# A change to a kernel

A Trainium2 kernel in Tile for eight cores. Each change is traced through the code before it is run; then its result is given, and at the end why.

## The inputs

From the reference program:

~~~python
kernel_name = 'mk_conv_seq_d2_conv_nchw256_57440d'
~~~

The reference program's inputs, by name, type and shape, before any split over the cores:

~~~text
x: bfloat16 [4, 256, 64, 64]
L0_conv_q_weight: bfloat16 [32, 256]
L0_conv_k_weight: bfloat16 [32, 256]
L0_conv_v_weight: bfloat16 [256, 256]
L0_conv_gamma: bfloat16 [1]
L1_conv_wf: bfloat16 [32, 256]
L1_conv_bf: bfloat16 [32]
L1_conv_wg: bfloat16 [32, 256]
L1_conv_bg: bfloat16 [32]
L1_conv_wh: bfloat16 [32, 256]
L1_conv_bh: bfloat16 [32]
L1_conv_wv: bfloat16 [256, 32]
L1_conv_bv: bfloat16 [256]
L1_conv_gamma: bfloat16 [1]
~~~

## The kernel

This version passes the check below.

~~~python
import concourse.bass as bass
import concourse.tile as tile
from concourse import mybir
from concourse.masks import make_identity
from concourse.libnrt import (
    PhysicalAddress,
    get_dma_mask_from_physical,
    logical_to_physical_core_id,
)
F32 = mybir.dt.float32
BF16 = mybir.dt.bfloat16
F16 = mybir.dt.float16
AF = mybir.ActivationFunctionType
OP = mybir.AluOpType
AX = mybir.AxisListType
ET = mybir.EngineType
HALF = 2048
QC = 256
NCH = HALF // QC
MS = 4096.0
PIECE = 512
def input_shard_spec():
    return {"x": (("core_a", "core_b"), None, None, None)}
def kernel(tc, ins, outs):
    nc = tc.nc
    out = outs[0].rearrange("b (t p) h w -> p b t (h w)", p=128)
    x = ins["x"].rearrange("b (t p) h w -> p (b t) (h w)", p=128)
    import contextlib
    with contextlib.ExitStack() as es:
        const = es.enter_context(tc.sbuf_pool(name="const", bufs=1))
        work = es.enter_context(tc.sbuf_pool(name="work", bufs=2))
        ppool = es.enter_context(tc.sbuf_pool(name="pp", bufs=4))
        ps_s = es.enter_context(tc.psum_pool(name="ps_s", bufs=2))
        ps_a = es.enter_context(tc.psum_pool(name="ps_a", bufs=1))
        ps_m = es.enter_context(tc.psum_pool(name="ps_m", bufs=2))
        pid = nc.sync.partition_id()
        half = pid % 2
        xsb = const.tile([128, 2, 2 * HALF], BF16, name="xsb")
        qk_nat = const.tile([64, 256], BF16, name="qk_nat")
        fgh_nat = const.tile([96, 256], BF16, name="fgh_nat")
        wv_nat = const.tile([128, 2, 256], BF16, name="wv_nat")
        wv1_nat = const.tile([128, 2, 32], BF16, name="wv1_nat")
        nc.scalar.dma_start(out=qk_nat[0:32], in_=ins["L0_conv_q_weight"][:, :])
        nc.scalar.dma_start(out=qk_nat[32:64], in_=ins["L0_conv_k_weight"][:, :])
        nc.scalar.dma_start(
            out=wv_nat[:],
            in_=ins["L0_conv_v_weight"][:, :].rearrange("(t p) c -> p t c", p=128),
        )
        for i, w in enumerate(["wf", "wg", "wh"]):
            nc.scalar.dma_start(
                out=fgh_nat[32 * i : 32 * i + 32], in_=ins["L1_conv_" + w][:, :]
            )
        nc.scalar.dma_start(
            out=wv1_nat[:],
            in_=ins["L1_conv_wv"][:, :].rearrange("(t p) c -> p t c", p=128),
        )
        for h, off in ((0, half * HALF), (1, (1 - half) * HALF)):
            for j in range(2):
                nc.sync.dma_start(
                    out=xsb[:, :, h * HALF + j * 1024 : h * HALF + (j + 1) * 1024],
                    in_=x[:, :, bass.ds(off + j * 1024, 1024)],
                )
        gam0 = const.tile([128, 1], BF16, name="gam0")
        gam1 = const.tile([128, 1], BF16, name="gam1")
        nc.gpsimd.dma_start(
            out=gam0[:], in_=ins["L0_conv_gamma"][:].unsqueeze(0).to_broadcast([128, 1])
        )
        nc.gpsimd.dma_start(
            out=gam1[:], in_=ins["L1_conv_gamma"][:].unsqueeze(0).to_broadcast([128, 1])
        )
        bcol = const.tile([128, 4], BF16, name="bcol")
        nc.gpsimd.memset(bcol[:], 0.0)
        nc.gpsimd.dma_start(out=bcol[0:32, 0:1], in_=ins["L1_conv_bf"][:].unsqueeze(1))
        nc.gpsimd.dma_start(out=bcol[64:96, 0:1], in_=ins["L1_conv_bf"][:].unsqueeze(1))
        nc.gpsimd.dma_start(out=bcol[0:32, 1:2], in_=ins["L1_conv_bg"][:].unsqueeze(1))
        nc.gpsimd.dma_start(out=bcol[0:32, 2:3], in_=ins["L1_conv_bh"][:].unsqueeze(1))
        bv_row = const.tile([1, 256], BF16, name="bv_row")
        nc.gpsimd.dma_start(out=bv_row[:], in_=ins["L1_conv_bv"][:].unsqueeze(0))
        identb = const.tile([128, 128], BF16, name="identb")
        identh = const.tile([128, 128], F16, name="identh")
        make_identity(nc, identb[:])
        make_identity(nc, identh[:])
        gam = const.tile([128, 2], F32, name="gam")
        nc.vector.tensor_copy(gam[:, 0:1], gam0[:])
        nc.vector.tensor_copy(gam[:, 1:2], gam1[:])
        bias = const.tile([128, 3], F32, name="bias")
        nc.vector.tensor_copy(bias[:, 0:2], bcol[:, 0:2])
        nc.vector.memset(bias[:, 2:3], 0.0)
        nc.vector.memset(bias[32:33, 1:3], MS)
        nc.vector.memset(bias[96:97, 2:3], MS)
        bh = const.tile([32, 1], BF16, name="bh")
        nc.vector.tensor_copy(bh[:], bcol[0:32, 2:3])
        wq = const.tile([128, 2, 128], BF16, name="wq")
        wk = const.tile([128, 2, 192], BF16, name="wk")
        wf = const.tile([128, 2, 128], BF16, name="wf")
        wg = const.tile([128, 2, 128], BF16, name="wg")
        wh = const.tile([128, 2, 32], BF16, name="wh")
        wvT = const.tile([128, 2, 256], BF16, name="wvT")
        wv1 = const.tile([33, 256], F16, name="wv1")
        wv1b = const.tile([32, 256], BF16, name="wv1b")
        for t in (wq, wk, wf, wg):
            nc.gpsimd.memset(t[:], 0.0)
        pt = ps_m.tile([128, 2, 64], BF16, name="pt", tag="ms")
        for c in range(2):
            nc.tensor.transpose(pt[:, c, :], qk_nat[:, c * 128 : c * 128 + 128], identb[0:64, 0:64])
        nc.vector.tensor_copy(wq[:, :, 0:32], pt[:, :, 0:32])
        nc.vector.tensor_copy(wq[:, :, 64:96], pt[:, :, 0:32])
        nc.vector.tensor_copy(wk[:, :, 64:96], pt[:, :, 32:64])
        pt = ps_m.tile([128, 2, 256], BF16, name="pt", tag="ms")
        for c in range(2):
            for o in range(2):
                nc.tensor.transpose(
                    pt[:, c, o * 128 : o * 128 + 128],
                    wv_nat[:, o, c * 128 : c * 128 + 128],
                    identb[:],
                )
        nc.vector.tensor_copy(wvT[:], pt[:])
        qa = const.tile([128, HALF], F16, name="qa")
        ka = const.tile([128, HALF], F16, name="ka")
        va = const.tile([128, 32, 258], F16, name="va")
        nc.gpsimd.memset(va[:, :, 256:257], 1.0)
        for j in range(4):
            pq = ps_m.tile([128, 512], F32, name="pq", tag="ms")
            for c in range(2):
                nc.tensor.matmul(
                    pq[:], wq[:, c, :], xsb[:, c, j * 512 : j * 512 + 512],
                    start=(c == 0), stop=(c == 1),
                )
            nc.vector.tensor_copy(qa[:, j * 512 : j * 512 + 512], pq[:])
            pk = ps_m.tile([128, 512], F32, name="pk", tag="ms")
            for h in range(2):
                for c in range(2):
                    nc.tensor.matmul(
                        pk[:],
                        wk[:, c, 64:192] if h == 0 else wk[:, c, 0:128],
                        xsb[:, c, h * HALF + j * 512 : h * HALF + j * 512 + 512],
                        start=(h == 0 and c == 0), stop=(h == 1 and c == 1),
                    )
            nc.scalar.activation(
                ka[:, j * 512 : j * 512 + 512], pk[:], AF.Identity, bias=bias[:, 2:3]
            )
        vorder = [t for j in range(16) for t in (j, 16 + j)]
        for i in range(16):
            pv = ps_m.tile([128, 2, 256], F32, name="pv", tag="ms")
            t0, t1 = vorder[2 * i], vorder[2 * i + 1]
            for k, t in enumerate((t0, t1)):
                for c in range(2):
                    nc.tensor.matmul(
                        pv[:, k, :], xsb[:, c, t * 128 : t * 128 + 128], wvT[:, c, :],
                        start=(c == 0), stop=(c == 1),
                    )
            eng = nc.vector.tensor_copy if i % 2 else nc.scalar.copy
            eng(va[:, bass.ds(t0, 2, step=16), 0:256], pv[:])
        pt = ps_m.tile([128, 2, 96], BF16, name="pt", tag="ms")
        for c in range(2):
            nc.tensor.transpose(pt[:, c, :], fgh_nat[:, c * 128 : c * 128 + 128], identb[0:96, 0:96])
        nc.vector.tensor_copy(wf[:, :, 0:32], pt[:, :, 0:32])
        nc.vector.tensor_copy(wf[:, :, 64:96], pt[:, :, 0:32])
        nc.vector.tensor_copy(wg[:, :, 0:32], pt[:, :, 32:64])
        nc.vector.tensor_copy(wh[:], pt[:, :, 64:96])
        pt = ps_m.tile([32, 256], BF16, name="pt", tag="ms")
        for c in range(2):
            nc.tensor.transpose(pt[:, c * 128 : c * 128 + 128], wv1_nat[:, c, :], identb[:])
        nc.vector.tensor_copy(wv1[0:32, :], pt[:])
        nc.vector.tensor_copy(wv1b[:], pt[:])
        pb = ps_m.tile([1, 256], F32, name="pb", tag="ms")
        nc.tensor.matmul(pb[:], bh[:], wv1b[:], start=True, stop=True)
        nc.vector.tensor_tensor(wv1[32:33, :], pb[:], bv_row[:], OP.add)
        fa = const.tile([128, HALF], F16, name="fa")
        ga = const.tile([128, HALF], F16, name="ga")
        ha = const.tile([128, 32, 34], F16, name="ha")
        y16 = const.tile([128, 2, HALF], F16, name="y16")
        mcol = [const.tile([128, 2, 128], F16, name=f"mcol{i}") for i in range(2)]
        for t in mcol:
            nc.gpsimd.memset(t[:], 0.0)
        nc.gpsimd.memset(ga[64:128, :], 0.0)
        nc.gpsimd.memset(ga[96:97, :], MS)
        nc.gpsimd.memset(ha[:, :, 32:34], 1.0)
        gbuf = const.tile([128, 4, 8, 2, PIECE], BF16, name="gbuf")
        def max_pass(qt, kt, c):
            mc = mcol[c % 2]
            for t in range(2):
                q0 = (2 * c + t) * 128
                mx = work.tile([128, 8], F32, name="mx", tag="mx", bufs=4)
                for j in range(4):
                    for r in range(2):
                        pm = ps_m.tile([128, 512], F32, name="pm", tag="ms")
                        nc.tensor.matmul(
                            pm[:],
                            qt[64 * r : 64 * r + 64, q0 : q0 + 128],
                            kt[64 * r : 64 * r + 64, j * 512 : j * 512 + 512],
                            start=True, stop=True,
                        )
                        nc.vector.reduce_max(mx[:, 2 * j + r : 2 * j + r + 1], pm[:], axis=AX.X)
                mm = work.tile([128, 1], F32, name="mm", tag="mm", bufs=4)
                nc.vector.reduce_max(mm[:], mx[:], axis=AX.X)
                nc.vector.tensor_scalar(
                    mc[:, t, bass.ds(32, 2, step=64)],
                    mm[:].to_broadcast([128, 2]),
                    -1.0 / MS, None, OP.mult,
                )
            pr = ps_m.tile([128, 2, 128], F16, name="pr", tag="ms")
            for t in range(2):
                nc.tensor.transpose(pr[:, t, :], mc[:, t, :], identh[:])
            for r in (32, 96):
                nc.vector.tensor_copy(
                    qt[r : r + 1, c * QC : c * QC + QC],
                    pr[r : r + 1, :, :].rearrange("p a b -> p (a b)"),
                )
        def attend(qt, kt, vt, nv, c):
            acc = [ps_a.tile([128, nv], F32, name=f"acc{t}", tag=f"acc{t}") for t in range(2)]
            for j in range(8):
                s = ps_s.tile([128, 2, 2, QC], F32, name="s", tag="s")
                for jj in range(2):
                    for r in range(2):
                        k0 = (2 * j + jj) * 128
                        nc.tensor.matmul(
                            s[:, r, jj, :],
                            kt[64 * r : 64 * r + 64, k0 : k0 + 128],
                            qt[64 * r : 64 * r + 64, c * QC : c * QC + QC],
                            start=True, stop=True,
                        )
                p = ppool.tile([128, 2, 2, QC], BF16, name="p", tag="p")
                nc.scalar.activation(p[:], s[:], AF.Exp)
                for r in range(2):
                    for jj in range(2):
                        kk = 16 * r + 2 * j + jj
                        for t in range(2):
                            nc.tensor.matmul(
                                acc[t][:],
                                p[:, r, jj, t * 128 : t * 128 + 128],
                                vt[:, kk, 0:nv],
                                start=(j == 0 and r == 0 and jj == 0),
                                stop=(j == 7 and r == 1 and jj == 1),
                            )
            return acc
        chips = [list(range(8))]
        with tc.collective(
            replica_groups=chips,
            shared_outs=[ga[:], ha[:], gbuf[:]],
            sems=6,
        ) as cc:
            xs, outsem = cc.sems[0:2], cc.sems[2:6]
            for c in range(NCH):
                max_pass(qa, ka, c)
                acc = attend(qa, ka, va, 257, c)
                pT = ps_m.tile([128, 2, QC], F16, name="pT", tag="ms")
                for t in range(2):
                    rc = work.tile([128, 1], F32, name="rc", tag="rc", bufs=4)
                    nc.vector.reciprocal(rc[:], acc[t][:, 256:257])
                    o = work.tile([128, 256], F16, name="o", tag="o", bufs=4)
                    nc.vector.tensor_scalar(
                        o[:], acc[t][:, 0:256], rc[:], gam[:, 0:1], OP.mult, OP.mult
                    )
                    for h in range(2):
                        nc.tensor.transpose(
                            pT[:, h, t * 128 : t * 128 + 128], o[:, h * 128 : h * 128 + 128], identh[:]
                        )
                cs = slice(c * QC, c * QC + QC)
                nc.vector.tensor_tensor(y16[:, :, cs], pT[:], xsb[:, :, cs], OP.add)
                pf = ps_m.tile([128, 2, QC], F32, name="pf", tag="ms")
                for w, k in ((wf, 0), (wg, 1)):
                    for h in range(2):
                        nc.tensor.matmul(
                            pf[:, k, :], w[:, h, :], y16[:, h, cs], start=(h == 0), stop=(h == 1)
                        )
                nc.vector.tensor_scalar(fa[:, cs], pf[:, 0, :], bias[:, 0:1], None, OP.add)
                nc.vector.tensor_scalar(ga[0:64, cs], pf[0:64, 1, :], bias[0:64, 1:2], None, OP.add)
                ph = ps_m.tile([128, 2, 32], F32, name="ph", tag="ms")
                for t in range(2):
                    for h in range(2):
                        q0 = c * QC + t * 128
                        nc.tensor.matmul(
                            ph[:, t, :], y16[:, h, q0 : q0 + 128], wh[:, h, :],
                            start=(h == 0), stop=(h == 1),
                        )
                nc.vector.tensor_copy(ha[:, 2 * c : 2 * c + 2, 0:32], ph[:])
                if c in (3, 7):
                    i = c // 4
                    gs = slice(i * 1024, i * 1024 + 1024)
                    for arm in tc.SwitchCoreId([ET.Pool], n=128):
                        me = arm.pa
                        to = PhysicalAddress.from_phys(me.phys ^ 1)
                        mask = get_dma_mask_from_physical(me.phys, me.phys ^ 1)
                        kw = dict(pid=to.pnc, routing_id=to.rid, dma_engine_mask=mask)
                        cc.remote_dma(ga[64:96, gs], ga[0:32, gs], remote_sem=xs[i], **kw)
                        cc.remote_dma(
                            ha[:, 16 + 8 * i : 24 + 8 * i, :].rearrange("p a b -> p (a b)"),
                            ha[:, 8 * i : 8 * i + 8, :].rearrange("p a b -> p (a b)"),
                            remote_sem=xs[i], **kw,
                        )
                    cc.wait_inc(xs[i], 32, acquire=[ga[64:96, gs], ha[:, 16 + 8 * i : 24 + 8 * i, :]])
            for c in range(NCH):
                max_pass(fa, ga, c)
                acc = attend(fa, ga, ha, 33, c)
                cs = slice(c * QC, c * QC + QC)
                if c % 2 == 0:
                    ot = work.tile([128, 2, PIECE], BF16, name="ot", tag="ot", bufs=2)
                px = ps_m.tile([33, QC], F16, name="px", tag="ms")
                for t in range(2):
                    rc = work.tile([128, 1], F32, name="rc", tag="rc", bufs=4)
                    nc.vector.reciprocal(rc[:], acc[t][:, 32:33])
                    o = work.tile([128, 33], F16, name="o1", tag="o1", bufs=4)
                    nc.vector.tensor_scalar(o[:], acc[t][:], rc[:], gam[:, 1:2], OP.mult, OP.mult)
                    nc.tensor.transpose(px[:, t * 128 : t * 128 + 128], o[:], identh[:])
                x0 = work.tile([33, QC], F16, name="x0", tag="x0")
                nc.vector.tensor_copy(x0[:], px[:])
                po = ps_m.tile([128, 2, QC], F32, name="po", tag="ms")
                for h in range(2):
                    nc.tensor.matmul(
                        po[:, h, :], wv1[:, h * 128 : h * 128 + 128], x0[:], start=True, stop=True
                    )
                o0 = (c % 2) * QC
                nc.vector.tensor_tensor(ot[:, :, o0 : o0 + QC], po[:], y16[:, :, cs], OP.add)
                if c % 2 == 1:
                    i = c // 2
                    nc.sync.dma_start(out=out[:, 0, :, i * PIECE : i * PIECE + PIECE], in_=ot[:])
                    for arm in tc.SwitchCoreId([ET.Pool, ET.SP], n=256):
                        lg, node = arm.logical, arm.node_id_4
                        root = logical_to_physical_core_id(lg - lg % 8, node)
                        if lg % 8 == 0:
                            cc.wait_inc(
                                outsem[i],
                                sum(
                                    get_dma_mask_from_physical(
                                        logical_to_physical_core_id(lg + r, node), root
                                    ).bit_count()
                                    for r in range(1, 8)
                                ),
                                acquire=[gbuf[:, i]],
                            )
                            for r in range(1, 8):
                                n0 = (r % 2) * HALF + i * PIECE
                                nc.sync.dma_start(
                                    out=out[:, r // 2, :, n0 : n0 + PIECE], in_=gbuf[:, i, r]
                                )
                        else:
                            to = PhysicalAddress.from_phys(root)
                            cc.remote_dma(
                                gbuf[:, i, lg % 8].rearrange("p a b -> p (a b)"),
                                ot[:].rearrange("p a b -> p (a b)"),
                                remote_sem=outsem[i],
                                pid=to.pnc, routing_id=to.rid,
                                dma_engine_mask=get_dma_mask_from_physical(arm.pa.phys, root),
                            )
~~~

## The check

Each version is built for the chip and then run in the instruction-level simulator with its race detector on. The run must end, and the outputs must be finite and agree with the reference within bounds. A version can fail by a data race, a semaphore race, a deadlock, NaN or inf, wrong values, a read of memory that it has not written, or a refusal by the build. The simulator fills memory that was never written with NaN and refuses most reads of bytes that still belong to an earlier tile. Tile gives a tile its slot at its first write; tiles of one tag take their slots in the order in which the code first writes them, while other ready work may be reordered; a deadlock over slots is found when the kernel is built. The race detector takes semaphore waits and drains, with what follows from them, as order. Queue order serves between TensorE's matmuls and transposes, except in the row-tile case below; on another engine it does not order a compute instruction's write after an earlier compute instruction's read, whatever the distance. It also counts as data races, when nothing orders them, two engines on one PSUM bank and 32-partition quadrant, reads included; two matmuls from different row tiles of one tiling mode into one bank and quadrant; and two Pool instructions in which different Q7 cores both read or both write the same 16 partitions, the cores being counted from each operand's start partition. A wait on an engine's compute instruction covers its earlier compute instructions. Most reads of SBUF or PSUM bytes last written under another tensor's name are refused, padding included.

## Change 1, to the kernel above

~~~diff
--- before.py
+++ after.py
@@ -90,6 +90,11 @@
         nc.vector.memset(bias[96:97, 2:3], MS)
         bh = const.tile([32, 1], BF16, name="bh")
         nc.vector.tensor_copy(bh[:], bcol[0:32, 2:3])
+        flag_i = const.tile([1, 1], mybir.dt.int32, name="flag_i")
+        ident1 = const.tile([128, 128], F32, name="ident1")
+        nc.vector.tensor_copy(ident1[:], identb[:])
+        ones = const.tile([128, 1], BF16, name="ones")
+        nc.vector.memset(ones[:], 1.0)
         wq = const.tile([128, 2, 128], BF16, name="wq")
         wk = const.tile([128, 2, 192], BF16, name="wk")
         wf = const.tile([128, 2, 128], BF16, name="wf")
@@ -98,107 +103,138 @@
         wvT = const.tile([128, 2, 256], BF16, name="wvT")
         wv1 = const.tile([33, 256], F16, name="wv1")
         wv1b = const.tile([32, 256], BF16, name="wv1b")
-        for t in (wq, wk, wf, wg):
-            nc.gpsimd.memset(t[:], 0.0)
-        pt = ps_m.tile([128, 2, 64], BF16, name="pt", tag="ms")
-        for c in range(2):
-            nc.tensor.transpose(pt[:, c, :], qk_nat[:, c * 128 : c * 128 + 128], identb[0:64, 0:64])
-        nc.vector.tensor_copy(wq[:, :, 0:32], pt[:, :, 0:32])
-        nc.vector.tensor_copy(wq[:, :, 64:96], pt[:, :, 0:32])
-        nc.vector.tensor_copy(wk[:, :, 64:96], pt[:, :, 32:64])
-        pt = ps_m.tile([128, 2, 256], BF16, name="pt", tag="ms")
-        for c in range(2):
-            for o in range(2):
-                nc.tensor.transpose(
-                    pt[:, c, o * 128 : o * 128 + 128],
-                    wv_nat[:, o, c * 128 : c * 128 + 128],
-                    identb[:],
-                )
-        nc.vector.tensor_copy(wvT[:], pt[:])
         qa = const.tile([128, HALF], F16, name="qa")
         ka = const.tile([128, HALF], F16, name="ka")
+        sq = const.tile([128, 2, HALF], BF16, name="sq")
         va = const.tile([128, 32, 258], F16, name="va")
-        nc.gpsimd.memset(va[:, :, 256:257], 1.0)
-        for j in range(4):
-            pq = ps_m.tile([128, 512], F32, name="pq", tag="ms")
-            for c in range(2):
-                nc.tensor.matmul(
-                    pq[:], wq[:, c, :], xsb[:, c, j * 512 : j * 512 + 512],
-                    start=(c == 0), stop=(c == 1),
-                )
-            nc.vector.tensor_copy(qa[:, j * 512 : j * 512 + 512], pq[:])
-            pk = ps_m.tile([128, 512], F32, name="pk", tag="ms")
-            for h in range(2):
-                for c in range(2):
-                    nc.tensor.matmul(
-                        pk[:],
-                        wk[:, c, 64:192] if h == 0 else wk[:, c, 0:128],
-                        xsb[:, c, h * HALF + j * 512 : h * HALF + j * 512 + 512],
-                        start=(h == 0 and c == 0), stop=(h == 1 and c == 1),
-                    )
-            nc.scalar.activation(
-                ka[:, j * 512 : j * 512 + 512], pk[:], AF.Identity, bias=bias[:, 2:3]
-            )
-        vorder = [t for j in range(16) for t in (j, 16 + j)]
-        for i in range(16):
-            pv = ps_m.tile([128, 2, 256], F32, name="pv", tag="ms")
-            t0, t1 = vorder[2 * i], vorder[2 * i + 1]
-            for k, t in enumerate((t0, t1)):
-                for c in range(2):
-                    nc.tensor.matmul(
-                        pv[:, k, :], xsb[:, c, t * 128 : t * 128 + 128], wvT[:, c, :],
-                        start=(c == 0), stop=(c == 1),
-                    )
-            eng = nc.vector.tensor_copy if i % 2 else nc.scalar.copy
-            eng(va[:, bass.ds(t0, 2, step=16), 0:256], pv[:])
-        pt = ps_m.tile([128, 2, 96], BF16, name="pt", tag="ms")
-        for c in range(2):
-            nc.tensor.transpose(pt[:, c, :], fgh_nat[:, c * 128 : c * 128 + 128], identb[0:96, 0:96])
-        nc.vector.tensor_copy(wf[:, :, 0:32], pt[:, :, 0:32])
-        nc.vector.tensor_copy(wf[:, :, 64:96], pt[:, :, 0:32])
-        nc.vector.tensor_copy(wg[:, :, 0:32], pt[:, :, 32:64])
-        nc.vector.tensor_copy(wh[:], pt[:, :, 64:96])
-        pt = ps_m.tile([32, 256], BF16, name="pt", tag="ms")
-        for c in range(2):
-            nc.tensor.transpose(pt[:, c * 128 : c * 128 + 128], wv1_nat[:, c, :], identb[:])
-        nc.vector.tensor_copy(wv1[0:32, :], pt[:])
-        nc.vector.tensor_copy(wv1b[:], pt[:])
-        pb = ps_m.tile([1, 256], F32, name="pb", tag="ms")
-        nc.tensor.matmul(pb[:], bh[:], wv1b[:], start=True, stop=True)
-        nc.vector.tensor_tensor(wv1[32:33, :], pb[:], bv_row[:], OP.add)
         fa = const.tile([128, HALF], F16, name="fa")
         ga = const.tile([128, HALF], F16, name="ga")
         ha = const.tile([128, 32, 34], F16, name="ha")
         y16 = const.tile([128, 2, HALF], F16, name="y16")
+        mxall = const.tile([128, 16, 8], F32, name="mxall")
+        mx0 = const.tile([128, 16, 8], F32, name="mx0")
         mcol = [const.tile([128, 2, 128], F16, name=f"mcol{i}") for i in range(2)]
+        gbuf = const.tile([128, 4, 8, 2, PIECE], BF16, name="gbuf")
+        for t in (wq, wk, wf, wg):
+            nc.vector.memset(t[:], 0.0)
+        nc.gpsimd.memset(va[:, :, 256:257], 1.0)
         for t in mcol:
             nc.gpsimd.memset(t[:], 0.0)
         nc.gpsimd.memset(ga[64:128, :], 0.0)
         nc.gpsimd.memset(ga[96:97, :], MS)
         nc.gpsimd.memset(ha[:, :, 32:34], 1.0)
-        gbuf = const.tile([128, 4, 8, 2, PIECE], BF16, name="gbuf")
-        def max_pass(qt, kt, c):
+        def clamp_copy(eng, dst, src):
+            eng(dst, src)
+        def wt_qk():
+            pt = ps_m.tile([128, 2, 64], BF16, name="pt", tag="ms")
+            for c in range(2):
+                nc.tensor.transpose(
+                    pt[:, c, :], qk_nat[:, c * 128 : c * 128 + 128], identb[0:64, 0:64]
+                )
+            nc.vector.tensor_copy(wq[:, :, 0:32], pt[:, :, 0:32])
+            nc.vector.tensor_copy(wq[:, :, 64:96], pt[:, :, 0:32])
+            nc.vector.tensor_copy(wk[:, :, 64:96], pt[:, :, 32:64])
+        def wt_v():
+            pt = ps_m.tile([128, 2, 256], BF16, name="pt", tag="ms")
+            for c in range(2):
+                for o in range(2):
+                    nc.tensor.transpose(
+                        pt[:, c, o * 128 : o * 128 + 128],
+                        wv_nat[:, o, c * 128 : c * 128 + 128],
+                        identb[:],
+                    )
+            nc.vector.tensor_copy(wvT[:], pt[:])
+        def wt_l1():
+            pt = ps_m.tile([128, 2, 96], BF16, name="pt", tag="ms")
+            for c in range(2):
+                nc.tensor.transpose(
+                    pt[:, c, :], fgh_nat[:, c * 128 : c * 128 + 128], identb[0:96, 0:96]
+                )
+            nc.vector.tensor_copy(wf[:, :, 0:32], pt[:, :, 0:32])
+            nc.vector.tensor_copy(wf[:, :, 64:96], pt[:, :, 0:32])
+            nc.vector.tensor_copy(wg[:, :, 0:32], pt[:, :, 32:64])
+            nc.vector.tensor_copy(wh[:], pt[:, :, 64:96])
+            pt = ps_m.tile([32, 256], BF16, name="pt", tag="ms")
+            for c in range(2):
+                nc.tensor.transpose(pt[:, c * 128 : c * 128 + 128], wv1_nat[:, c, :], identb[:])
+            nc.vector.tensor_copy(wv1[0:32, :], pt[:])
+            nc.vector.tensor_copy(wv1b[:], pt[:])
+            pb = ps_m.tile([1, 256], F32, name="pb", tag="ms")
+            nc.tensor.matmul(pb[:], bh[:], wv1b[:], start=True, stop=True)
+            nc.vector.tensor_tensor(wv1[32:33, :], pb[:], bv_row[:], OP.add)
+        def proj_q(j):
+            js = slice(j * 512, j * 512 + 512)
+            pq = ps_s.tile([128, 512], F32, name="pq", tag="s")
+            for c in range(2):
+                nc.tensor.matmul(pq[:], wq[:, c, :], xsb[:, c, js], start=(c == 0), stop=(c == 1))
+            nc.vector.tensor_copy(qa[:, js], pq[:])
+            nc.vector.tensor_tensor(sq[:, 0, js], qa[:, js], qa[:, js], OP.mult)
+        def proj_k(j):
+            js = slice(j * 512, j * 512 + 512)
+            pk = ps_s.tile([128, 512], F32, name="pk", tag="s")
+            for h in range(2):
+                for c in range(2):
+                    nc.tensor.matmul(
+                        pk[:],
+                        wk[:, c, 64:192] if h == 0 else wk[:, c, 0:128],
+                        xsb[:, c, h * HALF + j * 512 : h * HALF + j * 512 + 512],
+                        start=(h == 0 and c == 0), stop=(h == 1 and c == 1),
+                    )
+            nc.scalar.activation(ka[:, js], pk[:], AF.Identity, bias=bias[:, 2:3])
+            nc.vector.tensor_tensor(sq[:, 1, js], ka[:, js], ka[:, js], OP.mult)
+        vorder = [t for j in range(16) for t in (j, 16 + j)]
+        def proj_v(i):
+            pv = ps_m.tile([128, 2, 256], F32, name="pv", tag="ms")
+            t0, t1 = vorder[2 * i], vorder[2 * i + 1]
+            for k, t in enumerate((t0, t1)):
+                for c in range(2):
+                    nc.tensor.matmul(
+                        pv[:, k, :], xsb[:, c, t * 128 : t * 128 + 128], wvT[:, c, :],
+                        start=(c == 0), stop=(c == 1),
+                    )
+            eng = nc.vector.tensor_copy if i % 2 else nc.scalar.copy
+            eng(va[:, bass.ds(t0, 2, step=16), 0:256], pv[:])
+        def norms1():
+            pn = ps_a.tile([128, 3, 16], F32, name="pn", tag="acc0")
+            for t in range(16):
+                ts = slice(t * 128, t * 128 + 128)
+                for k, (a, r) in enumerate(((0, 0), (1, 0), (1, 64))):
+                    nc.tensor.matmul(
+                        pn[:, k, t : t + 1], sq[r : r + 32, a, ts], ones[r : r + 32, :],
+                        start=True, stop=True,
+                    )
+            nm = work.tile([128, 2], F32, name="nm")
+            nc.vector.reduce_max(nm[:, 0:1], pn[:, 0, :], axis=AX.X)
+            nc.vector.tensor_reduce(nm[:, 1:2], pn[:, 1:3, :], AX.XY, OP.max)
+            return nm
+        def norms2(nm):
+            pr = ps_a.tile([1, 2, 128], F32, name="prn", tag="acc1")
+            for k in range(2):
+                nc.tensor.transpose(pr[:, k, :], nm[:, k : k + 1], ident1[:])
+            n2 = work.tile([1, 2], F32, name="n2")
+            nc.vector.reduce_max(n2[:], pr[:], axis=AX.X)
+            fl = work.tile([1, 1], F32, name="fl")
+            nc.vector.tensor_tensor(fl[:], n2[:, 0:1], n2[:, 1:2], OP.mult)
+            nc.vector.tensor_scalar(flag_i[:], fl[:], 3600.0, None, OP.is_gt)
+        def max_unit(qt, kt, mx, t, jk):
+            for r in range(2):
+                pm = ps_m.tile([128, 512], F32, name="pm", tag="ms")
+                nc.tensor.matmul(
+                    pm[:],
+                    qt[64 * r : 64 * r + 64, t * 128 : t * 128 + 128],
+                    kt[64 * r : 64 * r + 64, jk * 512 : jk * 512 + 512],
+                    start=True, stop=True,
+                )
+                nc.vector.reduce_max(mx[:, t, 2 * jk + r : 2 * jk + r + 1], pm[:], axis=AX.X)
+        def max_rows(qt, mx, c):
             mc = mcol[c % 2]
-            for t in range(2):
-                q0 = (2 * c + t) * 128
-                mx = work.tile([128, 8], F32, name="mx", tag="mx", bufs=4)
-                for j in range(4):
-                    for r in range(2):
-                        pm = ps_m.tile([128, 512], F32, name="pm", tag="ms")
-                        nc.tensor.matmul(
-                            pm[:],
-                            qt[64 * r : 64 * r + 64, q0 : q0 + 128],
-                            kt[64 * r : 64 * r + 64, j * 512 : j * 512 + 512],
-                            start=True, stop=True,
-                        )
-                        nc.vector.reduce_max(mx[:, 2 * j + r : 2 * j + r + 1], pm[:], axis=AX.X)
-                mm = work.tile([128, 1], F32, name="mm", tag="mm", bufs=4)
-                nc.vector.reduce_max(mm[:], mx[:], axis=AX.X)
-                nc.vector.tensor_scalar(
-                    mc[:, t, bass.ds(32, 2, step=64)],
-                    mm[:].to_broadcast([128, 2]),
-                    -1.0 / MS, None, OP.mult,
-                )
+            mm = work.tile([128, 2], F32, name="mm", tag="mm", bufs=2)
+            nc.vector.reduce_max(mm[:], mx[:, 2 * c : 2 * c + 2, :], axis=AX.X)
+            nc.vector.tensor_scalar(
+                mc[:, :, bass.ds(32, 2, step=64)],
+                mm[:].unsqueeze(2).to_broadcast([128, 2, 2]),
+                -1.0 / MS, None, OP.mult,
+            )
             pr = ps_m.tile([128, 2, 128], F16, name="pr", tag="ms")
             for t in range(2):
                 nc.tensor.transpose(pr[:, t, :], mc[:, t, :], identh[:])
@@ -207,139 +243,236 @@
                     qt[r : r + 1, c * QC : c * QC + QC],
                     pr[r : r + 1, :, :].rearrange("p a b -> p (a b)"),
                 )
-        def attend(qt, kt, vt, nv, c):
-            acc = [ps_a.tile([128, nv], F32, name=f"acc{t}", tag=f"acc{t}") for t in range(2)]
-            for j in range(8):
-                s = ps_s.tile([128, 2, 2, QC], F32, name="s", tag="s")
-                for jj in range(2):
-                    for r in range(2):
-                        k0 = (2 * j + jj) * 128
-                        nc.tensor.matmul(
-                            s[:, r, jj, :],
-                            kt[64 * r : 64 * r + 64, k0 : k0 + 128],
-                            qt[64 * r : 64 * r + 64, c * QC : c * QC + QC],
-                            start=True, stop=True,
-                        )
-                p = ppool.tile([128, 2, 2, QC], BF16, name="p", tag="p")
-                nc.scalar.activation(p[:], s[:], AF.Exp)
+        stiles, ptiles, accs = {}, {}, {}
+        def S(L, c, j):
+            qt, kt = ((qa, ka), (fa, ga))[L]
+            s = ps_s.tile([128, 2, 2, QC], F32, name="s", tag="s")
+            for jj in range(2):
+                for r in range(2):
+                    k0 = (2 * j + jj) * 128
+                    nc.tensor.matmul(
+                        s[:, r, jj, :],
+                        kt[64 * r : 64 * r + 64, k0 : k0 + 128],
+                        qt[64 * r : 64 * r + 64, c * QC : c * QC + QC],
+                        start=True, stop=True,
+                    )
+            p = ppool.tile([128, 2, 2, QC], BF16, name="p", tag="p")
+            nc.scalar.activation(p[:], s[:], AF.Exp)
+            ptiles[L, c, j] = p
+        def PV(L, c, j):
+            vt, nv = ((va, 257), (ha, 33))[L]
+            if j == 0:
+                accs[L, c] = [
+                    ps_a.tile([128, nv], F32, name=f"acc{t}", tag=f"acc{t}") for t in range(2)
+                ]
+            acc, p = accs[L, c], ptiles.pop((L, c, j))
+            for t in range(2):
                 for r in range(2):
                     for jj in range(2):
-                        kk = 16 * r + 2 * j + jj
-                        for t in range(2):
-                            nc.tensor.matmul(
-                                acc[t][:],
-                                p[:, r, jj, t * 128 : t * 128 + 128],
-                                vt[:, kk, 0:nv],
-                                start=(j == 0 and r == 0 and jj == 0),
-                                stop=(j == 7 and r == 1 and jj == 1),
-                            )
-            return acc
-        chips = [list(range(8))]
+                        nc.tensor.matmul(
+                            acc[t][:],
+                            p[:, r, jj, t * 128 : t * 128 + 128],
+                            vt[:, 16 * r + 2 * j + jj, 0:nv],
+                            start=(j == 0 and r == 0 and jj == 0),
+                            stop=(j == 7 and r == 1 and jj == 1),
+                        )
+        def norm_out(L, c):
+            acc = accs.pop((L, c))
+            nv = (256, 33)[L]
+            os = []
+            for t in range(2):
+                rc = work.tile([128, 1], F32, name="rc", tag="rc", bufs=4)
+                nc.vector.reciprocal(rc[:], acc[t][:, 256 - 224 * L : 257 - 224 * L])
+                o = work.tile([128, nv], F16, name=f"o{L}", tag=f"o{L}", bufs=4)
+                nc.vector.tensor_scalar(
+                    o[:], acc[t][:, 0:nv], rc[:], gam[:, L : L + 1], OP.mult, OP.mult
+                )
+                os.append(o)
+            return os
+        def y_part(c, os):
+            cs = slice(c * QC, c * QC + QC)
+            pT = ps_m.tile([128, 2, QC], F16, name="pT", tag="ms")
+            for t in range(2):
+                for h in range(2):
+                    nc.tensor.transpose(
+                        pT[:, h, t * 128 : t * 128 + 128],
+                        os[t][:, h * 128 : h * 128 + 128], identh[:],
+                    )
+            nc.vector.tensor_tensor(y16[:, :, cs], pT[:], xsb[:, :, cs], OP.add)
+        def fgh_part(c):
+            cs = slice(c * QC, c * QC + QC)
+            pf = ps_m.tile([128, 2, QC], F32, name="pf", tag="ms")
+            for w, k in ((wf, 0), (wg, 1)):
+                for h in range(2):
+                    nc.tensor.matmul(
+                        pf[:, k, :], w[:, h, :], y16[:, h, cs], start=(h == 0), stop=(h == 1)
+                    )
+            ph = ps_m.tile([128, 2, 32], F32, name="ph", tag="ms")
+            for t in range(2):
+                for h in range(2):
+                    q0 = c * QC + t * 128
+                    nc.tensor.matmul(
+                        ph[:, t, :], y16[:, h, q0 : q0 + 128], wh[:, h, :],
+                        start=(h == 0), stop=(h == 1),
+                    )
+            nc.vector.tensor_scalar(ga[0:64, cs], pf[0:64, 1, :], bias[0:64, 1:2], None, OP.add)
+            nc.vector.tensor_scalar(fa[:, cs], pf[:, 0, :], bias[:, 0:1], None, OP.add)
+            nc.vector.tensor_copy(ha[:, 2 * c : 2 * c + 2, 0:32], ph[:])
+        order = es.enter_context(
+            tc.manual_schedule(engines={ET.PE, ET.Activation, ET.DVE})
+        )
+        wt_qk()
+        for j in (0, 1):
+            proj_q(j)
+            proj_k(j)
+        wt_v()
+        for j in (2, 3):
+            proj_q(j)
+            proj_k(j)
+        for i in range(3):
+            proj_v(i)
+        nm = norms1()
+        for i in range(3, 6):
+            proj_v(i)
+        norms2(nm)
+        for i in range(6, 16):
+            proj_v(i)
+        wt_l1()
+        unsafe = nc.values_load(flag_i[:])
+        with tc.If(unsafe > 0):
+            for c in range(NCH):
+                for t in (2 * c, 2 * c + 1):
+                    for jk in range(4):
+                        max_unit(qa, ka, mx0, t, jk)
+                max_rows(qa, mx0, c)
         with tc.collective(
-            replica_groups=chips,
-            shared_outs=[ga[:], ha[:], gbuf[:]],
-            sems=6,
+            replica_groups=[list(range(8))], shared_outs=[ga[:], ha[:], gbuf[:]], sems=8
         ) as cc:
-            xs, outsem = cc.sems[0:2], cc.sems[2:6]
+            xs, outsem = cc.sems[0:4], cc.sems[4:8]
+            def exchange(i):
+                gs = slice(i * 512, i * 512 + 512)
+                for arm in tc.SwitchCoreId([ET.Pool], n=128):
+                    me = arm.pa
+                    to = PhysicalAddress.from_phys(me.phys ^ 1)
+                    mask = get_dma_mask_from_physical(me.phys, me.phys ^ 1)
+                    kw = dict(
+                        remote_sem=xs[i], pid=to.pnc, routing_id=to.rid, dma_engine_mask=mask
+                    )
+                    cc.remote_dma(ga[64:96, gs], ga[0:32, gs], **kw)
+                    cc.remote_dma(
+                        ha[:, 16 + 4 * i : 20 + 4 * i, :].rearrange("p a b -> p (a b)"),
+                        ha[:, 4 * i : 4 * i + 4, :].rearrange("p a b -> p (a b)"),
+                        **kw,
+                    )
+                cc.wait_inc(xs[i], 32, acquire=[ga[64:96, gs], ha[:, 16 + 4 * i : 20 + 4 * i, :]])
+            todo = []
+            done = set()
+            S(0, 0, 0)
+            S(0, 0, 1)
+            pend = None
             for c in range(NCH):
-                max_pass(qa, ka, c)
-                acc = attend(qa, ka, va, 257, c)
-                pT = ps_m.tile([128, 2, QC], F16, name="pT", tag="ms")
-                for t in range(2):
-                    rc = work.tile([128, 1], F32, name="rc", tag="rc", bufs=4)
-                    nc.vector.reciprocal(rc[:], acc[t][:, 256:257])
-                    o = work.tile([128, 256], F16, name="o", tag="o", bufs=4)
-                    nc.vector.tensor_scalar(
-                        o[:], acc[t][:, 0:256], rc[:], gam[:, 0:1], OP.mult, OP.mult
-                    )
-                    for h in range(2):
-                        nc.tensor.transpose(
-                            pT[:, h, t * 128 : t * 128 + 128], o[:, h * 128 : h * 128 + 128], identh[:]
-                        )
-                cs = slice(c * QC, c * QC + QC)
-                nc.vector.tensor_tensor(y16[:, :, cs], pT[:], xsb[:, :, cs], OP.add)
-                pf = ps_m.tile([128, 2, QC], F32, name="pf", tag="ms")
-                for w, k in ((wf, 0), (wg, 1)):
-                    for h in range(2):
-                        nc.tensor.matmul(
-                            pf[:, k, :], w[:, h, :], y16[:, h, cs], start=(h == 0), stop=(h == 1)
-                        )
-                nc.vector.tensor_scalar(fa[:, cs], pf[:, 0, :], bias[:, 0:1], None, OP.add)
-                nc.vector.tensor_scalar(ga[0:64, cs], pf[0:64, 1, :], bias[0:64, 1:2], None, OP.add)
-                ph = ps_m.tile([128, 2, 32], F32, name="ph", tag="ms")
-                for t in range(2):
-                    for h in range(2):
-                        q0 = c * QC + t * 128
-                        nc.tensor.matmul(
-                            ph[:, t, :], y16[:, h, q0 : q0 + 128], wh[:, h, :],
-                            start=(h == 0), stop=(h == 1),
-                        )
-                nc.vector.tensor_copy(ha[:, 2 * c : 2 * c + 2, 0:32], ph[:])
-                if c in (3, 7):
-                    i = c // 4
-                    gs = slice(i * 1024, i * 1024 + 1024)
-                    for arm in tc.SwitchCoreId([ET.Pool], n=128):
-                        me = arm.pa
-                        to = PhysicalAddress.from_phys(me.phys ^ 1)
-                        mask = get_dma_mask_from_physical(me.phys, me.phys ^ 1)
-                        kw = dict(pid=to.pnc, routing_id=to.rid, dma_engine_mask=mask)
-                        cc.remote_dma(ga[64:96, gs], ga[0:32, gs], remote_sem=xs[i], **kw)
-                        cc.remote_dma(
-                            ha[:, 16 + 8 * i : 24 + 8 * i, :].rearrange("p a b -> p (a b)"),
-                            ha[:, 8 * i : 8 * i + 8, :].rearrange("p a b -> p (a b)"),
-                            remote_sem=xs[i], **kw,
-                        )
-                    cc.wait_inc(xs[i], 32, acquire=[ga[64:96, gs], ha[:, 16 + 8 * i : 24 + 8 * i, :]])
-            for c in range(NCH):
-                max_pass(fa, ga, c)
-                acc = attend(fa, ga, ha, 33, c)
-                cs = slice(c * QC, c * QC + QC)
-                if c % 2 == 0:
-                    ot = work.tile([128, 2, PIECE], BF16, name="ot", tag="ot", bufs=2)
+                for j in range(8):
+                    PV(0, c, j)
+                    if j + 2 < 8:
+                        S(0, c, j + 2)
+                    elif c + 1 < NCH:
+                        S(0, c + 1, j - 6)
+                    if pend is not None:
+                        if j == 0:
+                            y_part(c - 1, pend)
+                        elif j == 1:
+                            fgh_part(c - 1)
+                            pend = None
+                            if c % 2 == 0:
+                                exchange(c // 2 - 1)
+                                g = c // 2 - 1
+                                todo += [(t, g) for t in range(4 * g)]
+                                todo += [(t, k) for t in range(4 * g, 4 * g + 4) for k in range(g + 1)]
+                    if (j >= 4 and c % 2 == 0 or c % 2 == 1) and todo and (j % 2 == 0 or c >= 6):
+                        u = todo.pop(0)
+                        done.add(u)
+                        max_unit(fa, ga, mxall, *u)
+                pend = norm_out(0, c)
+            y_part(NCH - 1, pend)
+            fgh_part(NCH - 1)
+            exchange(3)
+            def left(c):
+                return [
+                    (t, k) for t in (2 * c, 2 * c + 1) for k in range(4) if (t, k) not in done
+                ]
+            def x0_part(os):
                 px = ps_m.tile([33, QC], F16, name="px", tag="ms")
                 for t in range(2):
-                    rc = work.tile([128, 1], F32, name="rc", tag="rc", bufs=4)
-                    nc.vector.reciprocal(rc[:], acc[t][:, 32:33])
-                    o = work.tile([128, 33], F16, name="o1", tag="o1", bufs=4)
-                    nc.vector.tensor_scalar(o[:], acc[t][:], rc[:], gam[:, 1:2], OP.mult, OP.mult)
-                    nc.tensor.transpose(px[:, t * 128 : t * 128 + 128], o[:], identh[:])
+                    nc.tensor.transpose(px[:, t * 128 : t * 128 + 128], os[t][:], identh[:])
                 x0 = work.tile([33, QC], F16, name="x0", tag="x0")
                 nc.vector.tensor_copy(x0[:], px[:])
+                return x0
+            ots = {}
+            def out_part(c, x0):
+                i = c // 2
+                if c % 2 == 0:
+                    ots[i] = work.tile([128, 2, PIECE], BF16, name="ot", tag="ot", bufs=2)
+                ot = ots[i]
                 po = ps_m.tile([128, 2, QC], F32, name="po", tag="ms")
                 for h in range(2):
                     nc.tensor.matmul(
                         po[:, h, :], wv1[:, h * 128 : h * 128 + 128], x0[:], start=True, stop=True
                     )
                 o0 = (c % 2) * QC
-                nc.vector.tensor_tensor(ot[:, :, o0 : o0 + QC], po[:], y16[:, :, cs], OP.add)
-                if c % 2 == 1:
-                    i = c // 2
-                    nc.sync.dma_start(out=out[:, 0, :, i * PIECE : i * PIECE + PIECE], in_=ot[:])
-                    for arm in tc.SwitchCoreId([ET.Pool, ET.SP], n=256):
-                        lg, node = arm.logical, arm.node_id_4
-                        root = logical_to_physical_core_id(lg - lg % 8, node)
-                        if lg % 8 == 0:
-                            cc.wait_inc(
-                                outsem[i],
-                                sum(
-                                    get_dma_mask_from_physical(
-                                        logical_to_physical_core_id(lg + r, node), root
-                                    ).bit_count()
-                                    for r in range(1, 8)
-                                ),
-                                acquire=[gbuf[:, i]],
+                nc.vector.tensor_tensor(
+                    ot[:, :, o0 : o0 + QC], po[:], y16[:, :, c * QC : c * QC + QC], OP.add
+                )
+                if c % 2 == 0:
+                    return
+                nc.sync.dma_start(out=out[:, 0, :, i * PIECE : i * PIECE + PIECE], in_=ot[:])
+                for arm in tc.SwitchCoreId([ET.Pool, ET.SP], n=256):
+                    lg, node = arm.logical, arm.node_id_4
+                    root = logical_to_physical_core_id(lg - lg % 8, node)
+                    if lg % 8 == 0:
+                        inc = 0
+                        for r in range(1, 8):
+                            src = logical_to_physical_core_id(lg + r, node)
+                            inc += get_dma_mask_from_physical(src, root).bit_count()
+                        cc.wait_inc(outsem[i], inc, acquire=[gbuf[:, i]])
+                        for r in range(1, 8):
+                            n0 = (r % 2) * HALF + i * PIECE
+                            nc.sync.dma_start(
+                                out=out[:, r // 2, :, n0 : n0 + PIECE], in_=gbuf[:, i, r]
                             )
-                            for r in range(1, 8):
-                                n0 = (r % 2) * HALF + i * PIECE
-                                nc.sync.dma_start(
-                                    out=out[:, r // 2, :, n0 : n0 + PIECE], in_=gbuf[:, i, r]
-                                )
-                        else:
-                            to = PhysicalAddress.from_phys(root)
-                            cc.remote_dma(
-                                gbuf[:, i, lg % 8].rearrange("p a b -> p (a b)"),
-                                ot[:].rearrange("p a b -> p (a b)"),
-                                remote_sem=outsem[i],
-                                pid=to.pnc, routing_id=to.rid,
-                                dma_engine_mask=get_dma_mask_from_physical(arm.pa.phys, root),
-                            )
+                    else:
+                        to = PhysicalAddress.from_phys(root)
+                        cc.remote_dma(
+                            gbuf[:, i, lg % 8].rearrange("p a b -> p (a b)"),
+                            ot[:].rearrange("p a b -> p (a b)"),
+                            remote_sem=outsem[i],
+                            pid=to.pnc, routing_id=to.rid,
+                            dma_engine_mask=get_dma_mask_from_physical(arm.pa.phys, root),
+                        )
+            for u in left(0):
+                max_unit(fa, ga, mxall, *u)
+            max_rows(fa, mxall, 0)
+            S(1, 0, 0)
+            S(1, 0, 1)
+            pend = None
+            for c in range(NCH):
+                nxt = left(c + 1) if c + 1 < NCH else []
+                for j in range(8):
+                    PV(1, c, j)
+                    if j == 4 and c + 1 < NCH:
+                        while nxt:
+                            max_unit(fa, ga, mxall, *nxt.pop(0))
+                        max_rows(fa, mxall, c + 1)
+                    if j + 2 < 8:
+                        S(1, c, j + 2)
+                    elif c + 1 < NCH:
+                        S(1, c + 1, j - 6)
+                    for _ in range(2 if len(nxt) > 4 - j else 1):
+                        if nxt:
+                            max_unit(fa, ga, mxall, *nxt.pop(0))
+                    if pend is not None and j == 0:
+                        x0 = x0_part(pend)
+                    if pend is not None and j == 1:
+                        out_part(c - 1, x0)
+                        pend = None
+                pend = norm_out(1, c)
+            out_part(NCH - 1, x0_part(pend))
~~~

### Trace

1. Hunks in order.
 - Hunk 1 adds `flag_i` [1,1] int32, `ident1` [128,128] F32 and `ones` [128,1] BF16.
 - Hunk 2 moves the weight and projection code into functions. It adds `sq` [128,2,2048] BF16, `mxall` and `mx0`, and moves `memset(t[:], 0.0)` for wq, wk, wf and wg to VectorE. `pq` and `pk` move to tag "s". `norms1` uses tag "acc0" and `norms2` uses "acc1". `max_pass` splits into `max_unit` and `max_rows`.
 - Hunk 3 splits attention into `S`, `PV` and `norm_out` under `tc.manual_schedule`. It puts the layer 0 max pass under `tc.If(unsafe > 0)`, makes four exchanges of 512 columns with eight semaphores, and interleaves layer 1 max units through `todo`, `done` and `left`.

2. PSUM space. `s` is 2*2*256*4 = 4096 bytes, which is two banks, times two slots: four banks. `acc0` and `acc1` take one bank each (257*4 = 1028 bytes; `pn` is 3*16*4 = 192; `prn` is 1024). "ms" takes two. The total is eight banks, as before. SBUF grows mainly by the 8 KiB of `sq`, and the largest tile remains `gbuf` at 64 KiB; the total is far from the limit.

3. New names and their writers. `ident1` is copied from `identb` after `make_identity`. `ones` is memset over all 128 rows. `sq[:, 0, js]` and `sq[:, 1, js]` are written for j = 0..3 before `norms1` is issued, covering 2048 columns each. `ka` is written on all 128 rows by the activation. `wk` is zeroed in full, so `wk[:, c, 64:192]` is defined. `flag_i` is written at the end of `norms2`, before `values_load`. `mx0` is filled at t = 2c and 2c+1, jk = 0..3, r = 0..1, which is eight columns, before `max_rows(qa, mx0, c)` reads them.

4. Does skipping the max pass spoil layer 0? Row 32 of `qa` comes from column 32 of `wq`, which is zero, and row 96 likewise. The 4096 in `ka` rows 32 and 96 then multiplies zero. The flag fires above 3600 for the product of squared norms, so an unflagged score is at most about 60. exp(60) is near 1e26, within BF16 and fp32 range, and 4096 such terms still fit. The values stay finite here.

5. The norm matmuls, with numbers. `pn = ps_a.tile([128, 3, 16], F32, name="pn", tag="acc0")` is 192 bytes per partition, inside one bank. For t = 0 the loop issues three matmuls:
 - k=0: lhsT `sq[0:32, 0, 0:128]`, rhs `ones[0:32]`, output `pn[:, 0, 0:1]`;
 - k=1: lhsT `sq[0:32, 1, 0:128]`, rhs `ones[0:32]`, output `pn[:, 1, 0:1]`;
 - k=2: lhsT `sq[64:96, 1, 0:128]`, rhs `ones[64:96]`, output `pn[:, 2, 0:1]`.
 Base partitions of lhsT and rhs agree each time, so the operands are legal. K is 32, so the row tile follows from the start partition: row tile 0 for the first two, the tile at row 64 for the third. M is 128, so every output covers all four quadrants. The columns differ, but the bank does not.

6. Does anything order k=1 against k=2? Both are TensorE writes, and both take their data from `sq` and `ones`, written by VectorE; a wait on VectorE orders each after its producer, not after the other matmul. No other engine reads `pn` between them: the first reader is `reduce_max(nm[:, 0:1], pn[:, 0, :])` after all 48. `tc.manual_schedule` fixes issue order only. The Trainium skill's PSUM page says that different row tiles may not access one PSUM bank at the same time and that software must synchronise them; for one or two columns it reports silently wrong sums. The stated check takes queue order between TensorE instructions except across row tiles, and names two row tiles of one tiling mode into one bank and quadrant as a race. Both matmuls use the 32-row, 128-column mode.

7. Does a later trip change this? At t = 7, k=2 writes `pn[:, 2, 7:8]` from row 64, and t = 8, k=0 follows from row 0 into the same bank. At t = 15 the pattern is the same. Every trip holds the pair, with no branch around it, since `nm = norms1()` runs on all cores. The columns being disjoint does not help, because the conflict is by bank and quadrant.

8. Do the other split-row matmuls share this? In `S`, `s[:, r, jj, :]` steps r by 2*256*4 = 2048 bytes, one bank, so row tile 0 and row tile 64 land in different banks. In `max_unit` each r has its own `pm` tile. Projections use K = 128. Only `pn` mixes row tiles in one bank of one tile.

9. Slots under the fixed order. `S(0,0,0)` and `S(0,0,1)` take both "s" slots. `PV(0,0,0)` needs the exp of j=0, which also frees the first slot, then `S(0,0,2)` takes it. At the middle, j = 6 issues `S(0, c+1, 0)`. `norm_out(0, c)` is coded before `PV(0, c+1, 0)` first writes the accumulators, so their release does not depend on later work. `ppool` has four slots and about three live `p` tiles. `fgh_part` holds `pf` and `ph`, two "ms" slots, both read before the next allocation. No cycle shows.

10. Exchange and units. At c = 2, j = 1, `fgh_part(1)` completes columns 0..511, then `exchange(0)` sends them; `todo` gains t = 0..3, k = 0. At c = 4, g = 1 adds (0..3, 1) and t = 4..7 with k = 0,1. At c = 6, g = 2 does likewise. Each unit reads only columns already exchanged on k. `exchange(3)` follows the last chunk, and `left(c)` issues the rest before `max_rows`. Each `xs[i]` is its own semaphore with a single wait of 32 for two transfers, matching the old count per pair of transfers.

11. `norms2` transposes F32 `nm` columns with F32 `ident1` into F32 `prn`, starting at row 0 with K = 128; a legal pair in one row tile. How `tc.If`, `values_load` and `tc.manual_schedule` combine is not in the printed lines.

12. Weighing. The fault in steps 5 to 7 is present on every schedule and early, before the collective. A build refusal over the new scheduling constructs is only possible. The forecast is a data race between the row 0 and row 64 matmuls into `pn`.

Verdict before the run: it fails with a data race (chance of passing: 8 in 100).

### Result

The version failed with a data race.

~~~text
concourse.bass_interp.WorkerRaceCondition: Worker process crashed during simulation: 1 (exit code 1), 2 (exit code 1), 3 (exit code 1), 4 (exit code 1), 5 (exit code 1), 6 (exit code 1), 7 (exit code 1), 8 (exit code 1)
Worker 1 raised bass_rust.PsumBankConflict: PSUM bank conflict (core 0): PE WRITE(pn_278) and the earlier PE WRITE(pn_278) both use PSUM bank 4, partitions 0-31, and nothing orders them: the earlier instruction is PE instruction #88 and engine PE is only synchronized with PE instructions through #68. PSUM collision: two Tensor Engine matmuls from different row tiles (stationary operands at SBUF partitions 0 and 64, tiling mode 32x128) write the same PSUM bank quadrant (partitions 0-127 and 0-127) without ordering. The PE array runs different row tiles of one tiling mode concurrently; on trn2 t [cut]
Prior Instruction I-280 :  PE Matmult out=[dt.float32@pn_278_set+16:[[48, 128], [1, 1]]] in=[dt.bfloat16@ones_165_set:[[1, 32], [1, 1]], dt.bfloat16@sq_177_set+2048:[[4096, 32], [1, 128]]] start_tensor_calc=True stop_tensor_calc=True tile_size=(32, 128) tile_position=(0, 0) ldweights=False  layer=timed_kernel
Current Instruction I-281 :  PE Matmult out=[dt.float32@pn_278_set+32:[[48, 128], [1, 1]]] in=[dt.bfloat16@ones_165_set+64:[[1, 32], [1, 1]], dt.bfloat16@sq_177_set+264192:[[4096, 32], [1, 128]]] start_tensor_calc=True stop_tensor_calc=True tile_size=(32, 128) tile_position=(64, 0) ldweights=False  layer=timed_kernel
Prior Instruction Traceback:
File "kernel.py", line 334, in kernel
nm = norms1()
File "kernel.py", line 202, in norms1
nc.tensor.matmul(
~~~

## Trying a fix

Steps 5 and 6 found it. I-280, stationary operand at partition 0, and I-281, at 64, both write `pn_278` in bank 4. A repair must put all `pn` matmuls on one row tile: 128 rows, with a zeroed mask selecting the 32 wanted. No bank is spare.

~~~diff
--- before.py
+++ after.py
@@ -94,6 +94,8 @@
         ident1 = const.tile([128, 128], F32, name="ident1")
         nc.vector.tensor_copy(ident1[:], identb[:])
-        ones = const.tile([128, 1], BF16, name="ones")
-        nc.vector.memset(ones[:], 1.0)
+        ones = const.tile([128, 2], BF16, name="ones")
+        nc.vector.memset(ones[:], 0.0)
+        nc.vector.memset(ones[0:32, 0:1], 1.0)
+        nc.vector.memset(ones[64:96, 1:2], 1.0)
         wq = const.tile([128, 2, 128], BF16, name="wq")
         wk = const.tile([128, 2, 192], BF16, name="wk")
@@ -201,5 +203,5 @@
                 for k, (a, r) in enumerate(((0, 0), (1, 0), (1, 64))):
                     nc.tensor.matmul(
-                        pn[:, k, t : t + 1], sq[r : r + 32, a, ts], ones[r : r + 32, :],
+                        pn[:, k, t : t + 1], sq[:, a, ts], ones[:, r // 64 : r // 64 + 1],
                         start=True, stop=True,
                     )
~~~

All 48 matmuls then use 128 rows from partition 0, so queue order serves between them. The mask drops the rows outside each block; the squares there are written and finite, at most 4096 * 4096 = 16777216 in BF16, so their products are zero. PSUM use is unchanged. The remaining risk is a fault hidden behind this early stop, in the `tc.If` or the interleaved layers, for which steps 9 and 10 show no sign. Chance of passing: 84 in 100.

The patched version passed the check.

The run confirms that one row tile clears the race and that nothing later fails in this check; the patched version was not run on a chip. The patch cures the fault and gives up concurrent row tiles in `norms1`. "must" and "No bank is spare" are false: the bank of `tag="acc1"` is free until `prn`. The bound 16777216 is not shown: `sq[:, 1, ts]` outside rows 0 to 31 includes data rows 64 to 95. The products need only finite squares, and squares of finite F16 values are finite in BF16.

## Why change 1 failed

The rule that decides is in the check and on the Trainium skill's PSUM page: queue order between TensorE writes does not serve across row tiles of one tiling mode in one bank and quadrant, and separate columns do not help. Before the change no norm matmuls existed; the split-row score matmuls wrote separate `pm` tiles, or separate banks of `s`. On a chip that page reports silently wrong sums at one or two columns, so the flag could be wrong.

The trace in hindsight. Steps 5 to 7 decided it: the start partitions, the single bank, the four quadrants and the missing order hold, and the pair named in step 6 is the one that the run reported.

Step 11 left open how `tc.If`, `values_load` and `tc.manual_schedule` combine. The first run reached simulation, so the build refusal weighed in step 12 did not occur. The patched version leaves these constructs, the slots of step 9 and the exchanges of step 10 as they are and passed the check, so no second fault showed there.

To carry over. When a change adds matmuls with K of at most 64 whose operands start in different row tiles of one tiling mode, check that their outputs share no PSUM bank and 32-partition quadrant, or that a wait or an explicit drain orders them; separate columns, in queue order, are not enough. Otherwise put them all on one row tile, as the patch does.
